# A change to a kernel

A Trainium2 kernel in raw Bass. Each change is traced through the code before it is run; then its result is given, and at the end why.

## The inputs

From the reference program:

~~~python
kernel_name = 'mk_seq_preln_d1_jaxref_r4_c6da50'
_drawn_inputs = setup_inputs
def setup_inputs(seed: int=0):
    np.random.seed(seed)
    _w = jnp.asarray
    def _L0_attn_setup():
        import jax, jax.numpy as jnp
        import numpy as np
        B, T, D = (4, 1024, 256)
        HD = 64
        H = D // HD
        C = 64
        key = jax.random.key(seed)
        k1, k2, k3 = jax.random.split(key, 3)
        out = jax.random.normal(k1, (B, T, D), jnp.float32)
        W_write = jax.random.normal(k2, (D, D), jnp.float32) * 0.03
        W_read = jax.random.normal(k3, (D, D), jnp.float32) * 0.03
        decay = jnp.full((H,), 4.6, jnp.float32)
        log_alpha = jnp.log(jnp.full((H,), 0.03, jnp.float32))
        return {'out': out, 'W_write': W_write, 'W_read': W_read, 'decay': decay, 'log_alpha': log_alpha}
    _L0_attn_in = _L0_attn_setup()
    def _L0_ffn_setup():
        import jax, jax.numpy as jnp
        import numpy as np
        NUM_EXPERTS = 8
        TOP_K = 2
        key = jax.random.key(seed)
        ks = jax.random.split(key, 6)
        B, S, D, F = (2, 512, 256, 1024)
        E = NUM_EXPERTS
        sd = 1.0 / np.sqrt(D)
        sf = 1.0 / np.sqrt(F)
        return {'x': jax.random.normal(ks[0], (B, S, D), dtype=jnp.float32), 'gate_w': jax.random.normal(ks[1], (E, D), dtype=jnp.float32) * sd, 'w1': jax.random.uniform(ks[2], (F, E, D), dtype=jnp.float32, minval=-sd, maxval=sd), 'b1': jax.random.uniform(ks[3], (E, F), dtype=jnp.float32, minval=-sd, maxval=sd), 'w2': jax.random.uniform(ks[4], (D, E, F), dtype=jnp.float32, minval=-sf, maxval=sf), 'b2': jax.random.uniform(ks[5], (E, D), dtype=jnp.float32, minval=-sf, maxval=sf)}
    _L0_ffn_in = _L0_ffn_setup()
    _d = {'L0_attn_out': _L0_attn_in['out'], 'L0_attn_W_write': _L0_attn_in['W_write'], 'L0_attn_W_read': _L0_attn_in['W_read'], 'L0_attn_decay': _L0_attn_in['decay'], 'L0_attn_log_alpha': _L0_attn_in['log_alpha'], 'L0_ffn_gate_w': _L0_ffn_in['gate_w'], 'L0_ffn_w1': _L0_ffn_in['w1'], 'L0_ffn_b1': _L0_ffn_in['b1'], 'L0_ffn_w2': _L0_ffn_in['w2'], 'L0_ffn_b2': _L0_ffn_in['b2']}
    _x0 = _d['L0_attn_out']
    _d['L0_attn_out'] = jax.random.normal(jax.random.fold_in(jax.random.key(seed), 1), (2, 2048, 256), dtype=_x0.dtype)
    del _x0
    return _d
def setup_inputs(seed=0):
    import zlib
    import numpy as np
    out = dict(_drawn_inputs(seed))
    spreads = {'L0_attn_decay': (4.599999904632568, 0.2), 'L0_attn_log_alpha': (-3.5065579414367676, 0.2)}
    factors = {'L0_ffn_b1': 8.0, 'L0_ffn_b2': 8.0}
    for name, (base, spread) in spreads.items():
        noise = np.random.default_rng([zlib.crc32(name.encode()), seed]).standard_normal(out[name].shape)
        drawn = base * np.exp(spread * noise) if base else spread * noise
        out[name] = jnp.asarray(drawn.astype(out[name].dtype))
    for name, factor in factors.items():
        out[name] = (out[name] * factor).astype(out[name].dtype)
    return out
~~~

## The kernel

This version passes the check below. Parts that the changes do not touch are left out, as marked.

~~~python
from contextlib import ExitStack
import numpy as np
import concourse.bass as bass
from concourse import mybir
F32 = mybir.dt.float32
F16 = mybir.dt.float16
BF16 = mybir.dt.bfloat16
I32 = mybir.dt.int32
U32 = mybir.dt.uint32
ALU = mybir.AluOpType
ACT = mybir.ActivationFunctionType
AX = mybir.AxisListType
P = 128
B, T, D = 2, 2048, 256
H, HD = 4, 64
E, F = 8, 1024
KD = D // P
MF = F // P
NCH = T // P
TOK = B * T
EPS = 1e-5
TILE = 256
CAP = TOK + TILE
NT = (2 * TOK + E * (TILE - 1)) // TILE
ROW = D + E + 1
WSCALE = 64.0
PIECE = 1024
NPIECE = E * 4
EW = 4 * PIECE
HIGH_LOW = ((0, 0), (0, 1), (1, 0))
LAG = 5
PEEL1 = LAG + 2
CONST = {}
# ... lines 34 to 39 left out
NCONST = _at
# ... lines 41 to 44 left out
    def put(name, value):
        a, w = CONST[name]
        c[:, a:a + w] = value
# ... lines 48 to 61 left out
def build(nc, x, w_write, w_read, decay, log_alpha, gate_w, experts, b1, b2, const, out):
    with ExitStack() as ctx:
        def sb(name, shape, dt=F32):
            return ctx.enter_context(nc.sbuf_tensor(name, shape, dt))
        def sem(name):
            return ctx.enter_context(nc.semaphore(name))
        sent = nc.dram_tensor("sent_rows", (E * CAP + TILE, ROW), F32, kind="Internal").ap()
# ... lines 69 to 71 left out
        def const_of(name, rows=P):
            a, w = CONST[name]
            return consts[0:rows, a:a + w]
        ident = const_of("ident")
        before = const_of("before")
        ident16 = sb("ident16", [P, P], F16)
        before16 = sb("before16", [P, P], BF16)
        ones16 = sb("ones16", [P, P], BF16)
        proj16 = sb("proj16", [P, 2, 2, KD * D], F16)
# ... lines 81 to 89 left out
        decayC = sb("decayC", [P, KD])
# ... lines 91 to 94 left out
        base = sb("base", [P, E])
# ... lines 96 to 103 left out
        ARENA = 16128
        arena = sb("arena", [P, ARENA])
        at = [0]
        def carve(words):
            a = at[0]
            at[0] += words
            assert at[0] <= ARENA, at[0]
            return arena[:, a:a + words]
# ... lines 112 to 121 left out
        xm = carve(2 * 2 * D).rearrange("p (s b d) -> p s b d", s=2, b=2)
        xmT = carve(2 * D).rearrange("p (b k t) -> p b k t", b=2, k=KD)
        row_words = carve(2 * 2 * ROW)
        row = row_words.rearrange("p (s b w) -> p s b w", s=2, b=2)
        proj_words = row_words[:, 0:2 * KD * D].rearrange("p (w c) -> p w c", w=2)
        state = carve(2 * D).rearrange("p (b k i) -> p b k i", b=2, k=KD)
        end_one = at[0]
        at[0] = 0
        wcur = carve(2 * EW).bitcast(F16).rearrange("p (s w) -> p s w", s=2)
        tile_in = carve(2 * 2 * ROW).rearrange("p (s c w) -> p s c w", s=2, c=2)
        tileT = carve(2 * 4 * TILE // 2).bitcast(F16).rearrange("p (s k t) -> p s k t", s=2, k=4)
        act = carve(2 * 2 * TILE).rearrange("p (s w) -> p s w", s=2)
        h_hi = carve(4 * TILE).bitcast(F16).rearrange("p (s m t) -> p s m t", s=4, m=2)
# ... lines 135 to 144 left out
        def small(w, dt=F32):
            a = small_at[0]
            small_at[0] += w
            v = tiny[:, a:a + w]
            return v if dt == F32 else v.bitcast(dt)
# ... lines 150 to 156 left out
        logit = by_batch(small(B * E))
        top = by_batch(small(B * 8))
        top_at = by_batch(small(B * 8, U32))
        shifted = by_batch(small(B * E))
        masked = by_batch(small(B * E))
        esum, rsum = small(B), small(B)
        slot_i = small(2 * B * 2, I32).rearrange("p (s w) -> p s w", s=2)
        slots = by_batch(small(B * E))
        assert small_at[0] <= 176
        pick = sb("pick", [P, B, 2, E])
        picked = sb("picked", [P, B, 2, E])
        mask = sb("mask", [P, B, E], BF16)
        psum = ctx.enter_context(nc.psum_tensor("psum", [P, 8, 512], F32))
        ps_xT = psum[:, 0, :].rearrange("p (b k t) -> p b k t", b=2, k=KD)
        ps_mT = psum[:, 1, :].rearrange("p (b k t) -> p b k t", b=2, k=KD)
        ps_rank = psum[:, 7, 0:B * E].rearrange("p (b e) -> p b e", b=B)
        ps_total = psum[:, 7, B * E:B * E + E]
# ... lines 174 to 177 left out
        ps_state = psum[:, 6, :].rearrange("p (b k i) -> p b k i", b=2, k=KD)
# ... lines 179 to 188 left out
        setup_pool = sem("setup_pool")
        x_in = [sem(f"x_in{s}") for s in range(2)]
        w_in = sem("w_in")
        row_out = [sem(f"row_out{s}") for s in range(2)]
        x1_out = [sem(f"x1_out{s}") for s in range(2)]
        zrow_out = sem("zrow_out")
        S = {n: sem(n) for n in (
            "stats1_done", "moments1_done", "ve1_done", "rs1_done", "xn_done", "xT_ps", "xT_done", "xcol_done", "xlo_done",
            "res_done", "keys_done", "queries_done", "val_ps", "val_done", "score_ps", "score_done",
            "read_ps", "read_done", "readlo_done", "state_ps", "state_done", "proj_ps",
            "x1_done", "stats2_done", "moments2_done", "ve2_done", "rs2_done", "xm_done", "hi_done", "lo_done",
            "mT_ps", "mT_done", "logit_ps", "logit_done", "top_done", "top_at_done", "shifted_done", "exp_done",
            "pick_done", "mask_done", "esum_done", "rsum_done", "masked_done", "rank_ps", "slots_done",
            "picked_done", "slot_i_done", "base_done", "gates_done", "token_done")}
        carrier = [sem("carrier_dve"), sem("carrier_pool")]
        padrow_done = sem("padrow_done")
        table_done = sem("table_done")
        buffers_free = sem("buffers_free")
# ... lines 207 to 214 left out
        def is_int(n):
            return isinstance(n, int)
        def active(n, lag):
            return not is_int(n) or 0 <= n - lag < NCH
        def reached(eng, name, n):
            if not is_int(n) or n >= 0:
                eng.wait_ge(S[name], n + 1)
        def plainly(eng, *waits):
            for s, v in waits:
                if not is_int(v) or v > 0:
                    eng.wait_ge(s, v)
            if any(not is_int(v) for s, v in waits):
                eng.sem_inc(carrier[eng is nc.gpsimd], 1)
        def loaded(eng, slot_sem, n, par, each=16):
            if not is_int(n) or n >= 0:
                eng.wait_ge(slot_sem, (n - par) * (each // 2) + each)
        def stage_one(eng, step):
            for n in range(PEEL1):
                step(n, n % 2)
            trips = (NCH - 1 - PEEL1) // 2
            with eng.Fori(0, trips) as j:
                step(2 * j + PEEL1, PEEL1 % 2)
                step(2 * j + PEEL1 + 1, (PEEL1 + 1) % 2)
            for n in range(PEEL1 + 2 * trips, NCH + LAG + 1):
                step(n, n % 2)
        def stored(eng):
            for s in range(2):
                eng.wait_ge(x1_out[s], 16 * NCH // 2)
            eng.wait_ge(zrow_out, 16)
        def res_of(n):
            a = (n % 4) * (B * D)
            v = res[:, a:a + B * D] if is_int(a) else res[:, bass.ds(a, B * D)]
            return v.rearrange("p (b d) -> p b d", b=B)
        def both(rows, n):
            v = rows[0:B * T, :].rearrange("(b t) d -> t b d", b=B)
            return v[n * P:(n + 1) * P] if is_int(n) else v[bass.ds(n * P, P)]
        def stage_two(eng, step):
            step(-1, 1)
            step(0, 0)
            step(1, 1)
            trips = (NT - 4) // 2
            with eng.Fori(0, trips) as j:
                step(2 * j + 2, 0)
                step(2 * j + 3, 1)
            for i in range(2 + 2 * trips, NT + 1):
                step(i, i % 2)
        def has(i):
            return not is_int(i) or 0 <= i < NT
        def came(eng, name, i, per=1, k=None):
            if not is_int(i) or i >= 0:
                eng.wait_ge(S2[name], i * per + (per if k is None else k + 1))
        @block.sync
        def _(sp):
            def load_x(n, par):
                reached(sp, "res_done", n - 2)
                reached(sp, "xn_done", n - 2)
                sp.dma_start(xt[:, par], both(x_rows, n)).then_inc(x_in[par], 16)
# ... lines 272 to 280 left out
            def step(n, par):
                if (active(n + 1, 0) and n > 0) if is_int(n) else True:
                    load_x(n + 1, 1 - par)
                if active(n, 0):
                    src = experts[2 * n:2 * n + 2] if is_int(n) else experts[bass.ds(2 * n, 2)]
                    o = 2 * n * PIECE
                    dst = weights[:, o:o + 2 * PIECE] if is_int(n) else weights[:, bass.ds(o, 2 * PIECE)]
                    sp.dma_start(dst.rearrange("p (a w) -> p a w", a=2),
                                 src.rearrange("a p w -> p a w")).then_inc(w_in, 16)
                if active(n, 3):
                    m = n - 3
                    reached(sp, "x1_done", m)
                    if active(n, 1):
                        reached(sp, "res_done", m + 2)
                    sp.dma_start(both(out, m), res_of(m)).then_inc(x1_out[1 - par], 16)
# ... lines 296 to 313 left out
            def load_tile(i, par):
                came(sp, "tileT_ps", i - 2)
                came(sp, "prep_done", i - 2)
                came(sp, "tok_done", i - 2)
                at_i = tile_row_i[0:1, i:i + 1] if is_int(i) else tile_row_i[0:1, bass.ds(i, 1)]
                r = r0 if is_int(i) and i == 0 else sp.value_load(at_i, min_val=0, max_val=E * CAP)
                sp.dma_start(tile_in[:, par].rearrange("p c w -> p (c w)"),
                             sent[bass.ds(r, TILE), :].rearrange("(p c) w -> p (c w)", c=2)).then_inc(tile_ld[par], 16)
                came(sp, "ybias_done", i - 2, 2)
                at_i = tile_exp_i[0:1, i:i + 1] if is_int(i) else tile_exp_i[0:1, bass.ds(i, 1)]
                e = sp.value_load(at_i, min_val=0, max_val=E - 1)
                sp.dma_start(b2_cur[:, par], b2[bass.ds(e, 1), :].to_broadcast([P, D])).then_inc(b2_in[par], 16)
            def step2(i, par):
                if has(i + 1):
                    load_tile(i + 1, 1 - par)
            stage_two(sp, step2)
        @block.gpsimd
        def _(pool):
# ... lines 332 to 334 left out
            for part in range(2):
                last = pool.memset(readsT[:, part, 0, :, :, 0:1], 0.0)
            last.then_inc(setup_pool, 1)
            pool.memset(zrow, 0.0).then_inc(setup_pool, 1)
            pool.memset(pad[:], 0.0).then_inc(setup_pool, 1)
            pool.wait_ge(setup_pool, 1)
            def step(n, par):
                for lag, moments, ve, rs, got, mid, end, used in (
                        (0, moments1, ve1, rs1, "moments1_done", "ve1_done", "rs1_done", "xn_done"),
                        (3, moments2, ve2, rs2, "moments2_done", "ve2_done", "rs2_done", "xm_done")):
                    if active(n, lag):
                        m = n - lag
                        plainly(pool, (S[got], m + 1))
                        pool.tensor_scalar(ve, moments[:, :, 1], EPS, None, ALU.add).then_inc(S[mid], 1)
                        reached(pool, mid, m)
                        reached(pool, used, m - 1)
                        pool.tensor_tensor(rs, ve, minus_half[:].to_broadcast([P, B]), ALU.pow).then_inc(S[end], 1)
                if active(n, 0):
                    reached(pool, "xn_done", n)
                    loaded(pool, x_in[par], n, par)
                    loaded(pool, x1_out[par], n - 4, par)
                    pool.tensor_tensor(res_of(n), xt[:, par], xn[:, par], ALU.add).then_inc(S["res_done"], 1)
                if active(n, 5):
                    m, mp = n - 5, 1 - par
                    if is_int(m) and m == 0:
                        pool.wait_ge(setup_dve, 18)
                    src = token_i[:, 2 * m:2 * m + 2] if is_int(m) else token_i[:, bass.ds(2 * m, 2)]
                    pool.tensor_copy(row[:, mp, :, ROW - 1].bitcast(I32), src).then_inc(S["token_done"], 1)
                    plainly(pool, *((S[name], m + 1) for name in
                                    ("token_done", "lo_done", "hi_done", "gates_done", "slot_i_done")))
                    for b in range(B):
                        for k in range(2):
                            at_bk = slot_i[:, mp, 2 * b + k:2 * b + k + 1]
                            pool.indirect_dma_start(
                                out=sent, out_offset=bass.IndirectOffsetOnAxis(ap=at_bk, axis=0),
                                in_=row[:, mp, b, :], in_offset=None).then_inc(row_out[mp], 16)
                if active(n, 4):
                    m = n - 4
                    reached(pool, "hi_done", m)
                    words = row[:, par, :, 0:D].bitcast(F16)
                    pool.tensor_tensor(words[:, :, D:2 * D], xm[:, par], words[:, :, 0:D],
                                       ALU.subtract).then_inc(S["lo_done"], 1)
            stage_one(pool, step)
            stored(pool)
            def step2(i, par):
                if is_int(i) and i == -1:
                    copy_tokens(0, 0)
                if has(i - 1):
                    for c in range(2):
                        plainly(pool, (S2["yout_done"], (i - 1) * 2 + c + 1), (S2["tok_done"], i),
                                (added, (i - 1) * 32))
                        pool.indirect_dma_start(
                            out=out, out_offset=bass.IndirectOffsetOnAxis(ap=tok_cur[:, 1 - par, c:c + 1], axis=0),
                            in_=yout[:, 1 - par, c], in_offset=None, compute_op=ALU.add).then_inc(added, 16)
                if has(i) and has(i + 1):
                    copy_tokens(i + 1, 1 - par)
            def copy_tokens(i, par):
                plainly(pool, (tile_ld[par], (i - par) * 8 + 16), (added, (i - 1) * 32))
                pool.tensor_copy(tok_cur[:, par], tile_in[:, par, :, ROW - 1].bitcast(I32)).then_inc(S2["tok_done"], 1)
# ... lines 394 to 396 left out
        def _(a):
# ... lines 398 to 413 left out
            def step(n, par):
# ... lines 415 to 421 left out
                if (0 < n - 1 <= NCH) if is_int(n) else True:
# ... lines 423 to 428 left out
                    a.activation(xnT[:, 0, par, :, :, P:P + 1].rearrange("p b k t -> p (b k) t"), src,
                                 ACT.Copy).then_inc(S["xcol_done"], 1)
                if is_int(n) and n == 1:
                    a.wait_ge(proj_in, 32)
                    a.activation(proj16[:, 0].rearrange("p w c -> p (w c)"), proj_words.rearrange("p w c -> p (w c)"),
                                 ACT.Copy, scale=WSCALE).then_inc(setup_act, 1)
                if active(n, 4):
                    m = n - 4
                    reached(a, "mT_ps", m)
                    reached(a, "logit_ps", m - 1)
                    a.activation(xmT.rearrange("p b k t -> p (b k t)"), ps_mT.rearrange("p b k t -> p (b k t)"),
                                 ACT.Copy).then_inc(S["mT_done"], 1)
                if active(n, 1):
                    m = n - 1
# ... lines 443 to 449 left out
                if active(n, 2):
                    m = n - 2
                    reached(a, "val_ps", m)
                    reached(a, "state_ps", m - 1)
                    reached(a, "read_ps", m - 1)
                    a.activation(vals, ps_val, ACT.Copy, scale=1.0 / WSCALE).then_inc(S["val_done"], 1)
                if active(n, 5):
                    m = n - 5
                    reached(a, "shifted_done", m)
                    a.activation(shifted, shifted, ACT.Exp).then_inc(S["exp_done"], 1)
                if active(n, 4):
                    m = n - 4
                    reached(a, "xm_done", m)
# ... lines 463 to 465 left out
                    a.activation(row[:, par, :, 0:D].bitcast(F16)[:, :, 0:D], xm[:, par],
                                 ACT.Copy).then_inc(S["hi_done"], 1)
                if active(n, 2):
                    m = n - 2
# ... lines 470 to 474 left out
                    a.activation(readsT[:, 0, 1 - par, :, :, 0:1].rearrange("p b k t -> p (b k) t"),
                                 ps_read[:, :, :, P - 1:P].rearrange("p b k t -> p (b k) t"),
                                 ACT.Copy).then_inc(S["read_done"], 1)
            stage_one(a, step)
            a.wait_ge(table_done, 1)
# ... lines 480 to 499 left out
                def split_high(part):
                    if part == 0:
                        came(a, "h_ps", i - 1, 4)
                        if is_int(i) and i == -1:
                            a.wait_ge(w_in, 16 * NCH)
                    if part == 2:
                        came(a, "l2_done", i - 1, 4)
                    w = 2 * part * PIECE
                    a.activation(wcur[:, 1 - par, w:w + PIECE], weights[:, bass.ds(e * EW + part * PIECE, PIECE)],
                                 ACT.Copy, scale=WSCALE).then_inc(S2["whi_done"], 1)
# ... lines 510 to 537 left out
        def _(v):
            v.wait_ge(setup_act, 1)
            v.tensor_scalar(gam[:], gam[:], 1.0, None, ALU.add).then_inc(setup_dve, 1)
            v.wait_ge(setup_dve, 1)
            v.reciprocal(gam[:], gam[:]).then_inc(setup_dve, 1)
            for got, table in ((1, alphas), (2, lng)):
                v.wait_ge(setup_act, got)
# ... lines 545 to 549 left out
            v.wait_ge(const_in, 16)
            v.tensor_copy(base[:], const_of("region")).then_inc(setup_dve, 1)
            v.tensor_copy(token_i[:], const_of("token")).then_inc(setup_dve, 1)
            v.tensor_copy(ident16[:], ident).then_inc(setup_dve, 1)
            v.tensor_copy(before16[:], before).then_inc(setup_dve, 1)
            v.wait_ge(setup_pool, 4)
            for c in range(2):
                a0 = CONST["padtoken"][0] + c
                v.tensor_copy(pad[:, c, ROW - 1:ROW].bitcast(I32), consts[:, a0:a0 + 1]).then_inc(setup_dve, 1)
            v.wait_ge(setup_dve, 13)
            def step(n, par):
                if active(n, 0):
                    plainly(v, (x_in[par], (n - par) * 8 + 16))
                    for b in range(B):
                        last = v.bn_stats(stats1[:, b], xt[:, par, b])
                    last.then_inc(S["stats1_done"], 1)
                if active(n, 1):
                    m = n - 1
# ... lines 568 to 579 left out
                if is_int(n) and n - 1 == NCH:
                    reached(v, "xcol_done", NCH - 1)
                    v.tensor_copy(xnT[:, 1, par, :, :, P:P + 1].rearrange("p b k t -> p (b k) t"),
                                  zcol[:]).then_inc(S["xlo_done"], 1)
                if active(n, 3):
                    m = n - 3
                    reached(v, "state_ps", m)
                    reached(v, "read_ps", m)
                    for side in range(2):
                        d = slice(side * HD, (side + 1) * HD)
                        for k in range(KD):
                            last = v.scalar_tensor_tensor(out=state[d, :, k, d], in0=state[d, :, k, d],
                                                          scalar=decayC[d, k:k + 1], in1=ps_state[d, :, k, d],
                                                          op0=ALU.mult, op1=ALU.add)
                    last.then_inc(S["state_done"], 1)
                if active(n, 0):
                    plainly(v, (S["stats1_done"], n + 1), (S["ve1_done"], n))
                    for b in range(B):
                        last = v.bn_aggr(moments1[:, b], stats1[:, b])
                    last.then_inc(S["moments1_done"], 1)
                if active(n, 3):
# ... lines 601 to 603 left out
                    v.scalar_tensor_tensor(out=res_of(m), in0=ps_proj, scalar=1.0 / WSCALE, in1=res_of(m),
                                           op0=ALU.mult, op1=ALU.add).then_inc(S["x1_done"], 1)
                if active(n, 2):
                    m = n - 2
                    if is_int(m) and m == 0:
                        v.wait_ge(setup_act, 7)
                        v.scalar_tensor_tensor(out=proj16[:, 1].rearrange("p w c -> p (w c)"),
                                               in0=proj_words.rearrange("p w c -> p (w c)"), scalar=WSCALE,
                                               in1=proj16[:, 0].rearrange("p w c -> p (w c)"), op0=ALU.mult,
                                               op1=ALU.subtract).then_inc(setup_dve, 1)
                        for side in range(2):
                            for k in range(KD):
                                v.tensor_tensor(decayM[:, side, k, :], decayM[:, side, k, :], before,
                                                ALU.mult).then_inc(setup_dve, 1)
                        v.wait_ge(setup_dve, 18)
                    reached(v, "score_ps", m)
# ... lines 620 to 624 left out
                if active(n, 3):
                    m = n - 3
                    plainly(v, (S["x1_done"], m + 1))
                    for b in range(B):
                        last = v.bn_stats(stats2[:, b], res_of(m)[:, b])
                    last.then_inc(S["stats2_done"], 1)
                if active(n, 5):
                    m = n - 5
                    plainly(v, (S["logit_done"], m + 1))
                    for b in range(B):
                        last = v.max(top[:, b], logit[:, b])
                    last.then_inc(S["top_done"], 1)
                if active(n, 5):
                    m = n - 5
                    reached(v, "top_done", m)
                    v.tensor_tensor(shifted, logit, top[:, :, 0:1].to_broadcast([P, B, E]),
                                    ALU.subtract).then_inc(S["shifted_done"], 1)
                    for b in range(B):
                        last = v.max_index(top_at[:, b], top[:, b], logit[:, b])
                    last.then_inc(S["top_at_done"], 1)
                if active(n, 3):
                    m = n - 3
                    plainly(v, (S["stats2_done"], m + 1), (S["ve2_done"], m))
                    for b in range(B):
                        last = v.bn_aggr(moments2[:, b], stats2[:, b])
                    last.then_inc(S["moments2_done"], 1)
                if active(n, 5):
                    m = n - 5
                    reached(v, "top_at_done", m)
                    v.tensor_tensor(pick[:], const_of("experts").unsqueeze(1).unsqueeze(1).to_broadcast([P, B, 2, E]),
                                    top_at[:, :, 0:2].unsqueeze(3).to_broadcast([P, B, 2, E]),
                                    ALU.is_equal).then_inc(S["pick_done"], 1)
                if active(n, 5):
                    m = n - 5
                    reached(v, "pick_done", m)
                    reached(v, "rank_ps", m - 1)
                    v.tensor_tensor(mask[:], pick[:, :, 0], pick[:, :, 1], ALU.add).then_inc(S["mask_done"], 1)
                if active(n, 1):
                    m = n - 1
                    if is_int(m) and m == 0:
                        v.wait_ge(setup_act, 6)
                    reached(v, "read_ps", m - 2)
                    for b in range(B):
# ... lines 668 to 678 left out
                    last.then_inc(S["xn_done"], 1)
                if active(n, 4):
                    m = n - 4
                    reached(v, "logit_ps", m)
                    reached(v, "top_at_done", m - 1)
                    v.tensor_copy(logit, ps_logit).then_inc(S["logit_done"], 1)
                if active(n, 3):
                    m = n - 3
                    reached(v, "rs2_done", m)
                    reached(v, "mT_ps", m - 2)
                    reached(v, "lo_done", m - 2)
                    for b in range(B):
                        last = v.tensor_scalar(xm[:, 1 - par, b], res_of(m)[:, b], moments2[:, b, 0:1],
                                               rs2[:, b:b + 1], ALU.subtract, ALU.mult)
                    last.then_inc(S["xm_done"], 1)
                if active(n, 5):
                    m, mp = n - 5, 1 - par
                    reached(v, "exp_done", m)
                    v.tensor_reduce(esum, shifted, AX.X, ALU.add).then_inc(S["esum_done"], 1)
                    reached(v, "mask_done", m)
                    v.tensor_tensor(masked, shifted, mask[:], ALU.mult).then_inc(S["masked_done"], 1)
                    reached(v, "rank_ps", m)
                    reached(v, "base_done", m - 1)
                    v.tensor_tensor(slots, ps_rank, base[:].unsqueeze(1).to_broadcast([P, B, E]),
                                    ALU.add).then_inc(S["slots_done"], 1)
                    reached(v, "esum_done", m)
                    v.reciprocal(rsum, esum).then_inc(S["rsum_done"], 1)
                    reached(v, "slots_done", m)
                    v.tensor_tensor(base[:], ps_total, base[:], ALU.add).then_inc(S["base_done"], 1)
                    v.tensor_tensor(picked[:], pick[:], slots.unsqueeze(2).to_broadcast([P, B, 2, E]),
                                    ALU.mult).then_inc(S["picked_done"], 1)
                    reached(v, "rsum_done", m)
                    reached(v, "masked_done", m)
                    loaded(v, row_out[mp], m - 2, mp, 64)
                    v.tensor_tensor(row[:, mp, :, D:D + E], masked, rsum.unsqueeze(2).to_broadcast([P, B, E]),
                                    ALU.mult).then_inc(S["gates_done"], 1)
                    reached(v, "picked_done", m)
                    with nc.allow_low_precision(reason="whole numbers below 2**24"):
                        v.tensor_reduce(slot_i[:, mp], picked[:].rearrange("p b k e -> p (b k) e"), AX.X,
                                        ALU.add).then_inc(S["slot_i_done"], 1)
                if active(n, 2):
                    m = n - 2
                    reached(v, "read_done", m)
                    for to, frm, slot in ((slice(1, P + 1), slice(0, P), par), (slice(0, 1), slice(P - 1, P), 1 - par)):
                        last = v.tensor_tensor(readsT[:, 1, slot, :, :, to].rearrange("p b k t -> p (b k) t"),
                                               ps_read[:, :, :, frm].rearrange("p b k t -> p (b k) t"),
                                               readsT[:, 0, slot, :, :, to].rearrange("p b k t -> p (b k) t"),
                                               ALU.subtract)
                    last.then_inc(S["readlo_done"], 1)
            stage_one(v, step)
            count = [0]
            def link(ins):
                count[0] += 1
                ins.then_inc(table_step, 1)
                v.wait_ge(table_step, count[0])
            cnt, tiles, ends = (tab[:, i * E:(i + 1) * E] for i in range(3))
            t_exp, t_end, t_off, t_row, t_cl, t_tmp = (tab[:, 3 * E + i * NT:3 * E + (i + 1) * NT] for i in range(6))
            J = TOK // TILE
            tileno = const_of("tile", 1)
            reached(v, "base_done", NCH - 1)
            v.tensor_copy(pad_row_i, base[0:1, :]).then_inc(padrow_done, 1)
            link(v.tensor_tensor(cnt, base[0:1, :], const_of("region", 1), ALU.subtract))
            c3 = cmp[:, 0:E * J].rearrange("p (e j) -> p e j", e=E)
# ... lines 742 to 767 left out
            def split(i, pair):
                came(v, "act_done", i, 4, pair)
                came(v, "l2_done", i - 1, 4, pair)
                hi = h_hi[:, pair].rearrange("p m t -> p (m t)")
                v.tensor_copy(hi, act[:, pair % 2]).then_inc(S2["hhi_done"], 1)
                came(v, "hhi_done", i, 4, pair)
                v.tensor_tensor(h_lo[:, pair].rearrange("p m t -> p (m t)"), act[:, pair % 2], hi,
                                ALU.subtract).then_inc(S2["split_done"], 1)
# ... lines 776 to 779 left out
                def split_low(part):
                    came(v, "whi_done", i + 1, 4, part)
                    w = 2 * part * PIECE
                    v.scalar_tensor_tensor(out=wcur[:, 1 - par, w + PIECE:w + 2 * PIECE],
                                           in0=weights[:, bass.ds(e * EW + part * PIECE, PIECE)], scalar=WSCALE,
                                           in1=wcur[:, 1 - par, w:w + PIECE], op0=ALU.mult,
                                           op1=ALU.subtract).then_inc(S2["wcur_done"], 1)
# ... lines 787 to 819 left out
        def _(pe):
            pe.wait_ge(const_in, 16)
            three = [(k, x, w) for k in range(KD) for x, w in HIGH_LOW]
            def step(n, par):
# ... lines 824 to 881 left out
                if active(n, 2):
# ... lines 883 to 890 left out
                    for b in range(B):
                        for k in range(KD):
                            pe.matmul(ps_read[:, b, k], state[:, b, k], queries[:, par, b, k], start=True, stop=True)
                            for side in range(2):
                                h = 2 * k + side
                                last = pe.matmul(ps_read[side * HD:(side + 1) * HD, b, k],
                                                 vals[:, b, h * HD:(h + 1) * HD], scores[:, b, side, k],
                                                 start=False, stop=True, skip_group_check=True)
                    last.then_inc(S["read_ps"], 1)
                if active(n, 5):
                    m = n - 5
# ... lines 902 to 907 left out
                    pe.matmul(ps_total, ones16[:], mask[:, 0], start=True, stop=False)
                    pe.matmul(ps_total, ones16[:], mask[:, 1], start=False, stop=True).then_inc(S["rank_ps"], 1)
                if active(n, 2):
                    m = n - 2
                    reached(pe, "keys_done", m)
                    for b in range(B):
                        for k in range(KD):
                            last = pe.matmul(ps_state[:, b, k], keys[:, par, b, k * P:(k + 1) * P],
                                             vals[:, b, k * P:(k + 1) * P], start=True, stop=True)
                    last.then_inc(S["state_ps"], 1)
            stage_one(pe, step)
            pe.wait_ge(table_done, 1)
            w1_of = lambda par, k, lo, m: wcur[:, par, k * 2 * PIECE + lo * PIECE + m * P:][:, 0:P]
            w2_of = lambda par, m, lo: wcur[:, par, (2 + m // 4) * 2 * PIECE + lo * PIECE + (m % 4) * D:][:, 0:D]
            def first(i, par, pair):
                s = pair % 2
                if pair == 0:
                    came(pe, "wcur_done", i, 4, 1)
                    came(pe, "tileT_done", i)
                if pair >= 2:
                    came(pe, "act_done", i, 4, pair - 2)
                else:
                    came(pe, "act_done", i - 1, 4, pair + 2)
                for mm in range(2):
                    m = 2 * pair + mm
                    n = 0
                    for k in range(KD):
                        for lo, part in ((0, k), (0, KD + k), (1, k)):
                            last = pe.matmul(ps_h[:, s, mm], w1_of(par, k, lo, m), tileT[:, par, part],
                                             start=(n == 0), stop=(n == 3 * KD - 1))
                            n += 1
                last.then_inc(S2["h_ps"], 1)
# ... lines 940 to 979 left out
def kernel(L0_attn_out, L0_attn_W_write, L0_attn_W_read, L0_attn_decay, L0_attn_log_alpha,
# ... lines 981 to 1000 left out
    args = [nc.dram_tensor(f"in_{n}", v.shape, mybir.dt.from_np(v.dtype), kind="ExternalInput").ap()
            for n, v in arrays.items()]
    out = nc.dram_tensor("out", (TOK + TILE, D), F32, kind="ExternalOutput").ap()
# ... lines 1004 to 1007 left out
~~~

## The check

Each version is built for the chip and then run in the instruction-level simulator with its race detector on. The run must end, and the outputs must be finite and agree with the reference within bounds. A version can fail by a data race, a semaphore race, a deadlock, NaN or inf, wrong values, a read of memory that it has not written, or a refusal by the build. The simulator fills memory that was never written with NaN and refuses most reads of bytes that still belong to an earlier tile.

## Change 1, to the kernel above

~~~diff
--- before.py
+++ after.py
@@ -125,6 +125,7 @@
         row = row_words.rearrange("p (s b w) -> p s b w", s=2, b=2)
         proj_words = row_words[:, 0:2 * KD * D].rearrange("p (w c) -> p w c", w=2)
         state = carve(2 * D).rearrange("p (b k i) -> p b k i", b=2, k=KD)
+        faded = carve(2 * D).rearrange("p (b k i) -> p b k i", b=2, k=KD)
         end_one = at[0]
         at[0] = 0
         wcur = carve(2 * EW).bitcast(F16).rearrange("p (s w) -> p s w", s=2)
@@ -195,7 +196,7 @@
         S = {n: sem(n) for n in (
             "stats1_done", "moments1_done", "ve1_done", "rs1_done", "xn_done", "xT_ps", "xT_done", "xcol_done", "xlo_done",
             "res_done", "keys_done", "queries_done", "val_ps", "val_done", "score_ps", "score_done",
-            "read_ps", "read_done", "readlo_done", "state_ps", "state_done", "proj_ps",
+            "read_ps", "read_done", "readlo_done", "state_ps", "state_done", "faded_done", "proj_ps",
             "x1_done", "stats2_done", "moments2_done", "ve2_done", "rs2_done", "xm_done", "hi_done", "lo_done",
             "mT_ps", "mT_done", "logit_ps", "logit_done", "top_done", "top_at_done", "shifted_done", "exp_done",
             "pick_done", "mask_done", "esum_done", "rsum_done", "masked_done", "rank_ps", "slots_done",
@@ -368,7 +369,7 @@
                             pool.indirect_dma_start(
                                 out=sent, out_offset=bass.IndirectOffsetOnAxis(ap=at_bk, axis=0),
                                 in_=row[:, mp, b, :], in_offset=None).then_inc(row_out[mp], 16)
-                if active(n, 4):
+                if active(n, 4) and not (is_int(n) and n > NCH + 1):
                     m = n - 4
                     reached(pool, "hi_done", m)
                     words = row[:, par, :, 0:D].bitcast(F16)
@@ -453,6 +454,14 @@
                     reached(a, "state_ps", m - 1)
                     reached(a, "read_ps", m - 1)
                     a.activation(vals, ps_val, ACT.Copy, scale=1.0 / WSCALE).then_inc(S["val_done"], 1)
+                if active(n, 2):
+                    m = n - 2
+                    reached(a, "state_done", m - 1)
+                    if is_int(m) and m == 0:
+                        a.wait_ge(setup_pool, 2)
+                    for k in range(KD):
+                        last = a.activation(faded[:, :, k], state[:, :, k], ACT.Copy, scale=decayC[:, k:k + 1])
+                    last.then_inc(S["faded_done"], 1)
                 if active(n, 5):
                     m = n - 5
                     reached(a, "shifted_done", m)
@@ -558,6 +567,60 @@
                 v.tensor_copy(pad[:, c, ROW - 1:ROW].bitcast(I32), consts[:, a0:a0 + 1]).then_inc(setup_dve, 1)
             v.wait_ge(setup_dve, 13)
             def step(n, par):
+                def choose():
+                    if active(n, 5):
+                        m = n - 5
+                        plainly(v, (S["logit_done"], m + 1))
+                        for b in range(B):
+                            last = v.max(top[:, b], logit[:, b])
+                        last.then_inc(S["top_done"], 1)
+                    if active(n, 5):
+                        m = n - 5
+                        reached(v, "top_done", m)
+                        v.tensor_tensor(shifted, logit, top[:, :, 0:1].to_broadcast([P, B, E]),
+                                        ALU.subtract).then_inc(S["shifted_done"], 1)
+                        for b in range(B):
+                            last = v.max_index(top_at[:, b], top[:, b], logit[:, b])
+                        last.then_inc(S["top_at_done"], 1)
+                    if active(n, 5):
+                        m = n - 5
+                        reached(v, "top_at_done", m)
+                        v.tensor_tensor(pick[:], const_of("experts").unsqueeze(1).unsqueeze(1).to_broadcast([P, B, 2, E]),
+                                        top_at[:, :, 0:2].unsqueeze(3).to_broadcast([P, B, 2, E]),
+                                        ALU.is_equal).then_inc(S["pick_done"], 1)
+                    if active(n, 5):
+                        m = n - 5
+                        reached(v, "pick_done", m)
+                        reached(v, "rank_ps", m - 1)
+                        v.tensor_tensor(mask[:], pick[:, :, 0], pick[:, :, 1], ALU.add).then_inc(S["mask_done"], 1)
+                def place():
+                    if active(n, 5):
+                        m, mp = n - 5, 1 - par
+                        reached(v, "exp_done", m)
+                        v.tensor_reduce(esum, shifted, AX.X, ALU.add).then_inc(S["esum_done"], 1)
+                        reached(v, "mask_done", m)
+                        v.tensor_tensor(masked, shifted, mask[:], ALU.mult).then_inc(S["masked_done"], 1)
+                        reached(v, "rank_ps", m)
+                        reached(v, "base_done", m - 1)
+                        v.tensor_tensor(slots, ps_rank, base[:].unsqueeze(1).to_broadcast([P, B, E]),
+                                        ALU.add).then_inc(S["slots_done"], 1)
+                        reached(v, "esum_done", m)
+                        v.reciprocal(rsum, esum).then_inc(S["rsum_done"], 1)
+                        reached(v, "slots_done", m)
+                        v.tensor_tensor(base[:], ps_total, base[:], ALU.add).then_inc(S["base_done"], 1)
+                        v.tensor_tensor(picked[:], pick[:], slots.unsqueeze(2).to_broadcast([P, B, 2, E]),
+                                        ALU.mult).then_inc(S["picked_done"], 1)
+                        reached(v, "rsum_done", m)
+                        reached(v, "masked_done", m)
+                        loaded(v, row_out[mp], m - 2, mp, 64)
+                        v.tensor_tensor(row[:, mp, :, D:D + E], masked, rsum.unsqueeze(2).to_broadcast([P, B, E]),
+                                        ALU.mult).then_inc(S["gates_done"], 1)
+                        reached(v, "picked_done", m)
+                        with nc.allow_low_precision(reason="whole numbers below 2**24"):
+                            v.tensor_reduce(slot_i[:, mp], picked[:].rearrange("p b k e -> p (b k) e"), AX.X,
+                                            ALU.add).then_inc(S["slot_i_done"], 1)
+                if is_int(n) and n > NCH:
+                    choose()
                 if active(n, 0):
                     plainly(v, (x_in[par], (n - par) * 8 + 16))
                     for b in range(B):
@@ -583,14 +646,14 @@
                                   zcol[:]).then_inc(S["xlo_done"], 1)
                 if active(n, 3):
                     m = n - 3
+                    reached(v, "faded_done", m)
                     reached(v, "state_ps", m)
                     reached(v, "read_ps", m)
                     for side in range(2):
                         d = slice(side * HD, (side + 1) * HD)
-                        for k in range(KD):
-                            last = v.scalar_tensor_tensor(out=state[d, :, k, d], in0=state[d, :, k, d],
-                                                          scalar=decayC[d, k:k + 1], in1=ps_state[d, :, k, d],
-                                                          op0=ALU.mult, op1=ALU.add)
+                        last = v.tensor_tensor(state[d, :, :, d].rearrange("p b k i -> p (b k) i"),
+                                               ps_state[d, :, :, d].rearrange("p b k i -> p (b k) i"),
+                                               faded[d, :, :, d].rearrange("p b k i -> p (b k) i"), ALU.add)
                     last.then_inc(S["state_done"], 1)
                 if active(n, 0):
                     plainly(v, (S["stats1_done"], n + 1), (S["ve1_done"], n))
@@ -628,37 +691,14 @@
                     for b in range(B):
                         last = v.bn_stats(stats2[:, b], res_of(m)[:, b])
                     last.then_inc(S["stats2_done"], 1)
-                if active(n, 5):
-                    m = n - 5
-                    plainly(v, (S["logit_done"], m + 1))
-                    for b in range(B):
-                        last = v.max(top[:, b], logit[:, b])
-                    last.then_inc(S["top_done"], 1)
-                if active(n, 5):
-                    m = n - 5
-                    reached(v, "top_done", m)
-                    v.tensor_tensor(shifted, logit, top[:, :, 0:1].to_broadcast([P, B, E]),
-                                    ALU.subtract).then_inc(S["shifted_done"], 1)
-                    for b in range(B):
-                        last = v.max_index(top_at[:, b], top[:, b], logit[:, b])
-                    last.then_inc(S["top_at_done"], 1)
                 if active(n, 3):
                     m = n - 3
                     plainly(v, (S["stats2_done"], m + 1), (S["ve2_done"], m))
                     for b in range(B):
                         last = v.bn_aggr(moments2[:, b], stats2[:, b])
                     last.then_inc(S["moments2_done"], 1)
-                if active(n, 5):
-                    m = n - 5
-                    reached(v, "top_at_done", m)
-                    v.tensor_tensor(pick[:], const_of("experts").unsqueeze(1).unsqueeze(1).to_broadcast([P, B, 2, E]),
-                                    top_at[:, :, 0:2].unsqueeze(3).to_broadcast([P, B, 2, E]),
-                                    ALU.is_equal).then_inc(S["pick_done"], 1)
-                if active(n, 5):
-                    m = n - 5
-                    reached(v, "pick_done", m)
-                    reached(v, "rank_ps", m - 1)
-                    v.tensor_tensor(mask[:], pick[:, :, 0], pick[:, :, 1], ALU.add).then_inc(S["mask_done"], 1)
+                if not is_int(n) or n <= NCH:
+                    choose()
                 if active(n, 1):
                     m = n - 1
                     if is_int(m) and m == 0:
@@ -682,6 +722,8 @@
                     reached(v, "logit_ps", m)
                     reached(v, "top_at_done", m - 1)
                     v.tensor_copy(logit, ps_logit).then_inc(S["logit_done"], 1)
+                if is_int(n) and n > NCH:
+                    place()
                 if active(n, 3):
                     m = n - 3
                     reached(v, "rs2_done", m)
@@ -691,31 +733,14 @@
                         last = v.tensor_scalar(xm[:, 1 - par, b], res_of(m)[:, b], moments2[:, b, 0:1],
                                                rs2[:, b:b + 1], ALU.subtract, ALU.mult)
                     last.then_inc(S["xm_done"], 1)
-                if active(n, 5):
-                    m, mp = n - 5, 1 - par
-                    reached(v, "exp_done", m)
-                    v.tensor_reduce(esum, shifted, AX.X, ALU.add).then_inc(S["esum_done"], 1)
-                    reached(v, "mask_done", m)
-                    v.tensor_tensor(masked, shifted, mask[:], ALU.mult).then_inc(S["masked_done"], 1)
-                    reached(v, "rank_ps", m)
-                    reached(v, "base_done", m - 1)
-                    v.tensor_tensor(slots, ps_rank, base[:].unsqueeze(1).to_broadcast([P, B, E]),
-                                    ALU.add).then_inc(S["slots_done"], 1)
-                    reached(v, "esum_done", m)
-                    v.reciprocal(rsum, esum).then_inc(S["rsum_done"], 1)
-                    reached(v, "slots_done", m)
-                    v.tensor_tensor(base[:], ps_total, base[:], ALU.add).then_inc(S["base_done"], 1)
-                    v.tensor_tensor(picked[:], pick[:], slots.unsqueeze(2).to_broadcast([P, B, 2, E]),
-                                    ALU.mult).then_inc(S["picked_done"], 1)
-                    reached(v, "rsum_done", m)
-                    reached(v, "masked_done", m)
-                    loaded(v, row_out[mp], m - 2, mp, 64)
-                    v.tensor_tensor(row[:, mp, :, D:D + E], masked, rsum.unsqueeze(2).to_broadcast([P, B, E]),
-                                    ALU.mult).then_inc(S["gates_done"], 1)
-                    reached(v, "picked_done", m)
-                    with nc.allow_low_precision(reason="whole numbers below 2**24"):
-                        v.tensor_reduce(slot_i[:, mp], picked[:].rearrange("p b k e -> p (b k) e"), AX.X,
-                                        ALU.add).then_inc(S["slot_i_done"], 1)
+                if not is_int(n) or n <= NCH:
+                    place()
+                if is_int(n) and n > NCH + 1 and active(n, 4):
+                    m = n - 4
+                    reached(v, "hi_done", m)
+                    words = row[:, par, :, 0:D].bitcast(F16)
+                    v.tensor_tensor(words[:, :, D:2 * D], xm[:, par], words[:, :, 0:D],
+                                    ALU.subtract).then_inc(S["lo_done"], 1)
                 if active(n, 2):
                     m = n - 2
                     reached(v, "read_done", m)
@@ -917,6 +942,9 @@
                     last.then_inc(S["state_ps"], 1)
             stage_one(pe, step)
             pe.wait_ge(table_done, 1)
+            pe.wait_ge(buffers_free, 1)
+            for _ in range(8):
+                pe.matmul(psum[:, 0, :], ident16[:], proj16[:, 0, 0], start=True, stop=True)
             w1_of = lambda par, k, lo, m: wcur[:, par, k * 2 * PIECE + lo * PIECE + m * P:][:, 0:P]
             w2_of = lambda par, m, lo: wcur[:, par, (2 + m // 4) * 2 * PIECE + lo * PIECE + (m % 4) * D:][:, 0:D]
             def first(i, par, pair):
~~~

### Trace

1. The hunks, in order.
 - `faded = carve(2 * D)...`: 512 fp32 words of the stage-one arena, `[P, 2, KD, 128]`.
 - The `S` table gains `faded_done`.
 - Pool: the `lo_done` block is skipped for integer `n > NCH + 1`, so n = 18, 19.
 - ACT: a new `active(n, 2)` block reads `state` and `decayC`, writes `faded`, increments `faded_done`.
 - DVE: closures `choose()` (top, shifted, top_at, pick, mask) and `place()` (esum through slot_i). `choose` opens the step for n > 16, `place` then precedes `xm`.
 - DVE: the state update becomes a `tensor_tensor` of `ps_state` and `faded`, with a wait on `faded_done`.
 - DVE: the old choose and place blocks go; for n <= 16 the closures are called.
 - DVE: takes over `lo_done` for n = 18, 19.
 - PE: after `table_done`, a wait on `buffers_free` and 8 matmuls into bank 0.

2. Arena. `faded` adds 2048 bytes per partition inside the fixed `ARENA = 16128`. The assert in `carve` decides, and lines 112 to 121 are left out, so no total can be formed. The carve stands before `end_one` and `at[0] = 0`, so stage-two offsets do not move. A refusal stays possible but nothing printed points to it.

3. ACT operands. `faded[:, :, k]` and `state[:, :, k]` are `[P, 2, 128]` fp32 in SBUF. The scale is `decayC[:, k:k+1]`, a `[P, 1]` fp32 operand; the Trainium skill's ScalarE page gives scale as an immediate or a per-partition pointer, whichever function is read. Both k values together cover all 512 words of `faded`.

4. Who writes `state` before n = 2? The setup memsets in lines 332 to 334 are left out. Printed after them are increments from readsT, zrow and pad, and DVE waits `setup_pool` 4 before using `pad`, so one increment lies in the omitted lines and readsT's is the second. ACT's `a.wait_ge(setup_pool, 2)` thus covers everything issued up to readsT. That the zeroing of `state` is among those lines is not visible. For `decayC`, the setup is omitted too. DVE waits `setup_act` 6 in its n = 1 step and `setup_dve` 13 before stepping; ACT at n = 2 first waits on `val_ps` 1, which descends from DVE's normalised chunk. Whether chunk 0's values lie behind the `setup_act` wait is partly in omitted lines; the n = 1 wait precedes DVE's n = 2 work, and other ACT inputs at n = 2 come through it. No printed line contradicts the order.

5. The recurrence. n = 2: m = 0, no `state_done` wait, `faded` = decay * 0, `faded_done` = 1. DVE n = 3: waits `faded_done` 1, `state_ps` 1, `read_ps` 1, writes `state`, `state_done` = 1. ACT n = 3: m = 1, waits `state_done` 1, rewrites `faded`. Could that rewrite overtake DVE's read? DVE's update both reads `faded` and increments `state_done` at its end, so no. Could DVE overwrite `state` under ACT's read? It waits `faded_done` m+1. PE's read of `state` is covered by `read_ps`. Last: ACT n = 17 waits `state_done` 15, which DVE n = 17 gives; DVE n = 18 waits `faded_done` 16. The value is state * decay + ps_state, as before.

6. The update's shapes. `state[d, :, :, d]` has strides 256 for b and 128 for k, so `(b k)` merges to 4 steps of 128; `ps_state` and `faded` have the same layout. The output is `[64, 4, 64]`, partitions start at 0 or 64 for all operands. One input is PSUM, the other SBUF, within the PSUM page's limit of one PSUM tensor input. Off-diagonal blocks of `state` remain untouched.

7. Does the new ACT wait close a cycle? ACT n waits on DVE's update of n-3, early in DVE step n. That update waits `faded_done` n-2 by count, given in ACT step n-1, and PE results of step n-1. For n > 16, `choose` comes first: it needs `logit_done` n-4 by count (DVE step n-1) and `rank_ps` of chunk n-6 (PE step n-1). ACT's `exp` now sits behind the state wait, but DVE asks for it only in `place`, after the update. No cycle in the printed waits.

8. `choose` moved. For n <= 16 it follows `bn_aggr` instead of surrounding it; each dependent pair has its own wait (`top_done`, `top_at_done`, `pick_done`). For n = 17, m = 12: `logit` of chunk 12 was copied at n = 16; chunk 13 is copied later in step 17 under `reached(v, "top_at_done", m - 1)`. `shifted` is overwritten after DVE's step-16 `masked`, which followed `exp_done`. `mask` is protected by `rank_ps` m-1. The last call, n = 20, handles m = 15.

9. `place` before `xm`, n = 17 and 18. Needs: exp chunk 12 at n = 17 (ACT after `shifted_done`), `rank_ps` chunk 12 (PE after mask), `row_out` of chunk 10, scattered by Pool in step 15. Chunk 14's `xm`, delayed at n = 17, is used by ACT's `hi` at n = 18. PE's order around lines 824 to 881 is left out; its mT for step 17 pairs with ACT's m = 13, made at DVE n = 16. No back edge appears.

10. `lo_done` now has two incrementing engines. Pool gives 1..14 (m = 13 at n = 17), DVE gives 15 and 16. Could DVE's 15th land before Pool's 14th and satisfy a wait for 14? DVE n = 18 runs the `xm` block with m = 15, which has `reached(v, "lo_done", m - 2)`, that is >= 14, before the new block. Only Pool can have supplied those 14, so the increments are ordered. At n = 19 there is no `xm` block, but DVE's own queue is strict FIFO and its 16th follows its 15th.

11. Slots and order of the moved `lo`. n = 18, par 0, m = 14: `xm` slot 0 was written at n = 17 with `1 - par` = 0; `row` slot 0. DVE waits `hi_done` 15, so ACT's half is complete. ACT overwrites the row slot itself, so its own wait (lines 463 to 465, left out) must guard the old scatter. Pool n = 19 takes m = 14 from `mp` = 0 and waits `lo_done` 15. n = 19 uses slot 1 for chunk 15, Pool n = 20 waits 16. The gates columns D to D+E do not touch the fp16 words of 0 to D.
 Cycle? DVE n = 18 needs `hi_done` 15, ACT needs `xm_done` 15 (DVE n = 17) and exp chunk 13 after DVE's `choose` at n = 18. Pool n = 17's scatter of chunk 12 needs DVE n = 17. All point backwards.

12. Reuse of the arena. `xm` was last read by Pool; now DVE reads it at n = 19, before `base_done` 16 at n = 20, after which the table is built. `faded` is last read at DVE n = 18. Both precede `table_done` in DVE's order.

13. PE warm-up. `ident16[:]` is `[128,128]` fp16, `proj16[:, 0, 0]` is `[128, 512]` fp16, output 512 fp32, exactly one 2 KiB bank. Both inputs have their own tensors outside the arena. Bank 0 held `ps_xT`; its readers on ACT and DVE ran by n = 17, before the exp that DVE awaited on the way to `table_done`. Stage-two users of bank 0 are omitted, but they would read PE output issued later, and PE matmuls complete in order. `start=True` leaves a finite discarded product. The raiser of `buffers_free` is left out; nothing of PE but its wait on `table_done` is between `stage_one` and the wait, and the name points to the end of stage one, so a hang would need it to hang on PE's stage two.

14. Weighing. No certain fault was found. The riskiest new access is DVE's `lo` write with its shared `lo_done` count, closed by `reached(v, "lo_done", m - 2)` at n = 18. Residual risks: the arena assert, the setup of `state` and `decayC`, and the hidden source of `buffers_free`. The forecast is that the version passes.

Verdict before the run: it passes the check (chance of passing: 81 in 100).

### Result

The version failed with a data race.

~~~text
RaceCondition: Single-core race (core 0)
WRITE(arena) without proper synchronization with prior op READ(arena) that updates row_out0 to 416, but this WRITE only waited on row_out0 >= 384. The prior op is SDMA packets on SWDGE queue 0 (qPoolDynamic) engines 0,1,2,3,4,5,6,7,8,9,10,11,12,13,14,15 (#49 on engine 0).
Prior Instruction I-944 :  PL DMACopy out=[dt.float32@sent_rows_set:[[265, 35072], [1, 265]]] in=[dt.float32@arena_set+11280:[[16128, 128], [1, 265]], dt.int32@tiny_set+125:[[176, 128], [1, 1]], R[Pool_last_index_942]] queue=qPoolDynamic mode=Copy oob_is_err=True cce_op=AluOpType.bypass single_packet=False ant_dge_precooked=False  update:S[row_out0]+=16
Current Instruction I-976 :  PL TensorCopy out=[dt.int32@arena_set+11544:[[16128, 128], [265, 2]]] in=[dt.int32@token_i_set+28:[[32, 128], [1, 2]]]  update:S[token_done]++1
~~~

## Trying a fix

The current instruction is Pool's token copy: `token_i` column 28 makes m = 14, so n = 19, and `mp` = 0. The prior one is a scatter from row slot 0. Each chunk adds 64 to `row_out0`, so 384 ends chunk 10 and 416 is chunk 12's second transfer; slot 0 is free at 448. Before the change, Pool's `lo` at n = 18 waited `hi_done` 15, and ACT's `hi` there likely waited for the scatter in left-out lines 463 to 465. The new `n > NCH + 1` condition skips that block and its wait. DVE took over both for its own write, but Pool still writes column `ROW - 1`. Chunk 15 has the same slip in slot 1. Pool needs the slot's full scatter count before each orphaned copy; waiting there directly keeps `lo` on DVE.

~~~diff
--- before.py
+++ after.py
@@ -361,4 +361,6 @@
                         pool.wait_ge(setup_dve, 18)
                     src = token_i[:, 2 * m:2 * m + 2] if is_int(m) else token_i[:, bass.ds(2 * m, 2)]
+                    if is_int(n) and n > NCH + 2:
+                        loaded(pool, row_out[mp], m - 2, mp, 64)
                     pool.tensor_copy(row[:, mp, :, ROW - 1].bitcast(I32), src).then_inc(S["token_done"], 1)
                     plainly(pool, *((S[name], m + 1) for name in
~~~

At n = 19 `loaded` gives 12 * 32 + 64 = 448 on `row_out0`; at n = 20 it gives (13 - 1) * 32 + 64 = 448 on `row_out1`. Pool issued those scatters at n = 17 and 18, so neither wait can hang, and the slot's next scatter follows the wait. At n = 18 Pool's own `lo` of n = 17 still covers chunk 13. No space is added. What remains is a second fault hidden behind this one, in left-out stage-two or PE lines. Chance of passing: 85 in 100.

The patched version passed the check.

The run confirms that the missing wait was the fault of the message and that nothing else fails the check; the patched version was not run on a chip. The patch cures the fault and gives up nothing of the change: `lo` stays on DVE, and each added wait stands before one copy that needs it. No run tested the wait for chunk 15 alone. That ACT's `hi` used to carry the order rests on left-out lines.

## Why change 1 failed

The rule comes from the DMA page of the Trainium skill: only the full completion count shows that a DMA has finished. Before the change, Pool's own `reached(pool, "hi_done", m)`, one step before each token copy, likely passed ACT's wait for the slot's scatter on to Pool. On a chip a late read could send chunk 14's token with chunk 12's row (not run).

The trace in hindsight. Step 11 is the incomplete one: "ACT overwrites the row slot itself, so its own wait (lines 463 to 465, left out) must guard the old scatter." That sentence is not contradicted by the run, but it covers only ACT's write. Of the row's other columns the step looked only at the gates columns, and it named `lo_done` 15 for Pool at n = 19 without noting that this wait follows the token copy.

No step visited `pool.tensor_copy(row[:, mp, :, ROW - 1].bitcast(I32), src)`. Step 1 recorded that Pool's block was skipped, but the wait that left with it was never listed. The copy had no `row_out` wait of its own before the change either, so it depended on the waits that stood earlier in Pool's queue.

Step 14 therefore misplaced the risk in the count of `lo_done`; step 10's numbers for that count hold.

To carry over. When a block moves to another engine, list the waits that leave the old queue with it, and for each later access on that queue which relied on one of them, find the wait that still orders it. Where the other party is a DMA, a wait that covers the DMA's full count, directly or through another engine, orders it.
